# A change to a kernel

A Trainium2 kernel in raw Bass. Each change is traced through the code before it is run; then its result is given, and at the end why.

## The inputs

From the reference program:

~~~python
kernel_name = 'mk_adj_ffn_d1_adj_r2_adc160'
_drawn_inputs = setup_inputs
def setup_inputs(seed: int=0):
    np.random.seed(seed)
    _w = jnp.asarray
    def _rec_inputs():
        import jax
        import jax.numpy as jnp
        _gk = jax.random.key(seed)
        x = -0.0005207 + 1.001 * jax.random.normal(jax.random.fold_in(_gk, 1), (2048, 256), jnp.float32)
        _a = jax.random.bernoulli(jax.random.fold_in(_gk, 2), 0.00390625, (2048, 2048))
        adj = _a.astype(jnp.int32)
        return (x, adj)
    x, adj = _rec_inputs()
    def _L0_gnn_setup():
        import jax, jax.numpy as jnp
        import numpy as np
        HEAD_SIZE = 8
        QK_DIM = 256
        V_DIM = 256
        N = 2048
        ATT_DIM = QK_DIM // HEAD_SIZE
        SCALE = ATT_DIM ** (-0.5)
        NEG_FILL = jnp.float32(-9000000000000000.0)
        key = jax.random.key(seed)
        k1, k2, k3, k4 = jax.random.split(key, 4)
        x1 = jax.random.normal(k1, (N, QK_DIM), dtype=jnp.float32)
        x2 = jax.random.normal(k2, (N, QK_DIM), dtype=jnp.float32)
        v = jax.random.normal(k3, (N, V_DIM), dtype=jnp.float32)
        adj = jax.random.randint(k4, (N, N), 0, 2, dtype=jnp.int32)
        return {'x1': x1, 'x2': x2, 'v': v, 'adj': adj}
    _L0_gnn_all = _L0_gnn_setup()
    _L0_gnn_in = {k: v for k, v in _L0_gnn_all.items() if k in ('x2', 'v')}
    del _L0_gnn_all
    def _L0_ffn_setup():
        import jax, jax.numpy as jnp
        import numpy as np
        TOP_K = 2
        key = jax.random.key(seed)
        ks = jax.random.split(key, 7)
        B, S, D = (4, 2048, 256)
        E, H = (16, 4 * 256)
        s_in = 1.0 / np.sqrt(D)
        s_h = 1.0 / np.sqrt(H)
        return {'x': jax.random.normal(ks[0], (B, S, D), dtype=jnp.float32), 'Wg': jax.random.normal(ks[1], (D, E), dtype=jnp.float32) * s_in, 'bg': jnp.zeros((E,), dtype=jnp.float32), 'W1': jax.random.normal(ks[2], (E, D, H), dtype=jnp.float32) * s_in, 'b1': jnp.zeros((E, H), dtype=jnp.float32), 'W2': jax.random.normal(ks[3], (E, H, D), dtype=jnp.float32) * s_h, 'b2': jnp.zeros((E, D), dtype=jnp.float32)}
    _L0_ffn_all = _L0_ffn_setup()
    _L0_ffn_in = {k: v for k, v in _L0_ffn_all.items() if k in ('Wg', 'bg', 'W1', 'b1', 'W2', 'b2')}
    del _L0_ffn_all
    return {'x': x, 'adj': adj, 'L0_gnn_x2': _L0_gnn_in['x2'], 'L0_gnn_v': _L0_gnn_in['v'], 'L0_ffn_Wg': _L0_ffn_in['Wg'], 'L0_ffn_bg': _L0_ffn_in['bg'], 'L0_ffn_W1': _L0_ffn_in['W1'], 'L0_ffn_b1': _L0_ffn_in['b1'], 'L0_ffn_W2': _L0_ffn_in['W2'], 'L0_ffn_b2': _L0_ffn_in['b2']}
def setup_inputs(seed=0):
    import zlib
    import numpy as np
    out = dict(_drawn_inputs(seed))
    spreads = {'L0_ffn_bg': (0.0, 0.1), 'L0_ffn_b1': (0.0, 0.1), 'L0_ffn_b2': (0.0, 0.1)}
    factors = {}
    for name, (base, spread) in spreads.items():
        noise = np.random.default_rng([zlib.crc32(name.encode()), seed]).standard_normal(out[name].shape)
        drawn = base * np.exp(spread * noise) if base else spread * noise
        out[name] = jnp.asarray(drawn.astype(out[name].dtype))
    for name, factor in factors.items():
        out[name] = (out[name] * factor).astype(out[name].dtype)
    return out
~~~

## The kernel

This version passes the check below. Parts that the changes do not touch are left out, as marked.

~~~python
import math
from collections import namedtuple
from contextlib import ExitStack
import concourse.bass as bass
from concourse import mybir
F32, F32R, BF16, I32, U32 = mybir.dt.float32, mybir.dt.float32r, mybir.dt.bfloat16, mybir.dt.int32, mybir.dt.uint32
ALU = mybir.AluOpType
ACT = mybir.ActivationFunctionType
AX = mybir.AxisListType
Shared = namedtuple("Shared", "place banks ident ones ahead scattered t_done s_done pv_done x1_out")
KEYS_AT, SCORES_AT, PROBS_AT, VALUES_AT, ARENA = 0, 65536, 98304, 163840, 180224
Programs = namedtuple("Programs", "sync gpsimd scalar vector tensor")
def attention_stage(nc, ctx, shared, experts, x, adj, x2, v, wg, bg, x1, slots_x, first_rows, region):
    ident, ones, ahead, scattered = shared.ident, shared.ones, shared.ahead, shared.scattered
    t_done, s_done, pv_done, x1_out = shared.t_done, shared.s_done, shared.pv_done, shared.x1_out
    E = wg.shape[1]
    TOPK = 2
    N, D = x.shape
    H = 8
    DH = D // H
    P = 128
    NT = N // P
    KS = 3 * DH
    HALF = N // 2
    BANK = 512
    GRP = N // BANK
    BPG = BANK // P
    BATCH = 4
    SM = 4
    SCALE = DH ** -0.5
    MASKED = 9000000000000000.0
    EPS = 1e-5
    x_t = x.rearrange("(t p) d -> t p d", p=P)
# ... lines 34 to 39 left out
    DC = D // P
    REGION = region
    WIDTH = slots_x.shape[1]
    ID, WT = D, D + 1
    def sb(name, shape, dt):
        return ctx.enter_context(nc.sbuf_tensor(name, shape, dt))
    def sem(name):
        return ctx.enter_context(nc.semaphore(name))
    keysT = shared.place("keysT", [KS, H, N], F32R, KEYS_AT)
    scores = shared.place("scores", [P, SM, N], F32, SCORES_AT)
    probsT = shared.place("probsT", [P, H, NT, P], F32, PROBS_AT)
# ... lines 51 to 57 stand in the diff
    x_res = sb("x_res", [P, D], F32)
    att = sb("att", [P, D], F32)
# ... lines 60 to 65 left out
    nscale = sb("nscale", [P, NT], F32)
    stats = x1_sb[:, 0:6 * NT].rearrange("p (t c) -> p t c", c=6)
    veps, rstd, newton = (x1_sb[:, (6 + i) * NT:(7 + i) * NT] for i in range(3))
    wg_sb = sb("wg_sb", [P, DC, E], F32)
    bg_bc = sb("bg_bc", [P, E], F32)
    before = sb("before", [P, P], BF16)
    iota_e = sb("iota_e", [P, E], F32)
    y_mid = sb("y_mid", [P, D], F32)
    y_row = sb("y_row", [P, TOPK, WIDTH], F32)
    pad_id = sb("pad_id", [P, 1], F32)
    row_id = sb("row_id", [P, 1], F32)
# ... lines 77 to 83 stand in the diff
    y_veps, y_rstd, y_newton = (y_small[:, i:i + 1] for i in range(3))
    y_bits = sb("y_bits", [P, 1], I32)
# ... lines 86 to 88 left out
    top_at = sb("top_at", [P, TOPK], F32)
    pos = xn[:, TOPK * E:TOPK * E + E]
    at12 = xn[:, 0:TOPK * E].rearrange("p (k e) -> p k e", e=E)
# ... lines 92 to 97 left out
    x2_all = scores[:, 0:2, :].rearrange("p a n -> p (a n)").rearrange("p (t d) -> p t d", d=D)
    k_nat = [scores[:, 2 + i // 2, i % 2 * HALF:i % 2 * HALF + H * KS].rearrange("p (h c d) -> p h c d", c=3, d=DH)
             .bitcast(F32R) for i in range(4)]
    s_ps, t_ps, (o_ps, a_ps) = shared.banks[0:2], shared.banks[2:4], shared.banks[4:6]
    x_in, v_in, pads_ready, padded = sem("x_in"), sem("v_in"), sem("pads_ready"), sem("padded")
    pad_step, ids_ready = sem("pad_step"), sem("ids_ready")
    x2_in = [sem(f"x2_in{i}") for i in range(4)]
    ident_zero, ident_ready = sem("ident_zero"), sem("ident_ready")
    k_hi, k_split, k_tr, k_dve, k_act = sem("k_hi"), sem("k_split"), sem("k_tr"), sem("k_dve"), sem("k_act")
    ln_step, ln_ready = sem("ln_step"), sem("ln_ready")
# ... lines 108 to 114 stand in the diff
    den_ready, att_ready, x1_ready = sem("den_ready"), sem("att_ready"), sem("x1_ready")
    wg_in, stats_step, stats_ready = sem("wg_in"), sem("stats_step"), sem("stats_ready")
    route_step, pool_waited, row_normed = sem("route_step"), sem("pool_waited"), sem("row_normed")
    yT_done, yT_ev, lg_done, lg_ready = sem("yT_done"), sem("yT_ev"), sem("lg_done"), sem("lg_ready")
    picked, ranked, ranks_ready, slots_found = sem("picked"), sem("ranked"), sem("ranks_ready"), sem("slots_found")
    lg_step, centred = sem("lg_step"), sem("centred")
    diff_ready, ediff_ready, wt_step, wt_ready = sem("diff_ready"), sem("ediff_ready"), sem("wt_step"), sem("wt_ready")
# ... lines 122 to 127 stand in the diff
    WT_SUM, POS, AHEAD, WT_FIRST, CHOSEN, WT_SECOND, SLOTS = 21, 22, 23, 24, 26, 27, 28
    def routed(r, what):
        return SLOTS * (r - FAST) + what
    last_small = sb("last_small", [P, 2, 4], F32)
    last_of = sb("last_of", [P, 2, TOPK], U32)
    last_pos = sb("last_pos", [P, E], F32)
    last_chosen = sb("last_chosen", [P, TOPK, E], F32)
# ... lines 135 to 141 stand in the diff
    def copied(groups, it, h, g=GRP - 1):
        return (it * H + h) * len(groups) + sum(1 for i in groups if i <= g)
    FIRST, MID, LAST, DRAIN = range(4)
    def back(phase, it, h, d):
        if phase == FIRST and h < d or phase == DRAIN and h >= d:
            return None
        return (it, h - d) if h >= d else (it - 1, h - d + H)
    def wait(eng, s, value):
        if not isinstance(value, int) or value > 0:
            eng.wait_ge(s, value)
    def tiles(step):
        step(FIRST, 0, 0)
        for it in range(1, NT - 1):
            step(MID, it, it % 2)
        step(LAST, NT - 1, 1)
    def to_route(it):
        return None if isinstance(it, int) and it < 2 else it - 2
# ... lines 159 to 169 left out
    def sync(sp):
        sp.dma_start(x2_all[:, 0:4, :], x2_p[:, 0:4, :]).then_inc(x2_in[0], 16)
        sp.dma_start(x_q[:, :], x_t[0]).then_inc(xq_in, 16)
        for i in range(1, 4):
            sp.dma_start(x2_all[:, 4 * i:4 * i + 4, :], x2_p[:, 4 * i:4 * i + 4, :]).then_inc(x2_in[i], 16)
# ... lines 175 to 177 left out
        experts.load_biases(sp)
        sp.dma_start(bg_bc[:, :], bg.rearrange("(a e) -> a e", a=1).to_broadcast([P, E])).then_inc(wg_in, 16)
        def pad_regions():
            sp.wait_ge(pads_ready, 1)
            for e in range(E):
                row = e * REGION
                whole = first_rows // P * P
                sp.dma_start(slots_x[row:row + whole, :].rearrange("(c p) w -> p c w", p=P),
                             pad_row.unsqueeze(1).to_broadcast([P, whole // P, WIDTH])).then_inc(padded, 16)
                sp.dma_start(slots_x[row + whole:row + first_rows, :], pad_row[0:first_rows - whole, :]).then_inc(padded, 16)
        def tile(phase, it, odd):
            if phase in (FIRST, MID):
                wait(sp, xn_done, it + 1)
                sp.dma_start(x_q[:, :], x_t[it + 1]).then_inc(xq_in, 16)
            if phase != FIRST:
                wait(sp, x1_ready, it - 1)
# ... lines 194 to 199 stand in the diff
        sp.dma_start(x_res[:, :], x_t[NT - 1]).then_inc(xr_in, 16)
        sp.wait_ge(t_done, GRP * (H * NT - 2))
        sp.wait_ge(s_done, 2 * H * NT)
        experts.load_weights(sp, 0)
        sp.wait_ge(t_done, GRP * H * NT)
        experts.load_weights(sp, 1)
        sp.wait_ge(x1_ready, NT)
        sp.dma_start(x1_t[NT - 1], x1_sb[:, :]).then_inc(x1_out, 16)
    def gpsimd(pool):
        pool.dma_start(masks[0][:, :], adj_t[0]).then_inc(adj_in, 16)
        nc.gpsimd.memset(ident[:, :], 0.0).then_inc(ident_zero, 1)
# ... lines 211 to 213 left out
        pool.wait_ge(ident_zero, 1)
        nc.gpsimd.affine_select(out=ident[:, :], in_=ident[:, :], compare_op=ALU.not_equal, fill=1.0, base=0,
# ... lines 216 to 246 stand in the diff
        nc.gpsimd.memset(y_row[:, :, WT + 1:WIDTH], 0.0)
        nc.gpsimd.iota(row_id[:, :], pattern=[[0, 1]], base=0, channel_multiplier=1, allow_small_or_imprecise_dtypes=True)
# ... lines 249 to 290 left out
        def scatter(r):
# ... lines 292 to 300 left out
            pool.sem_inc(slots_found, 1)
# ... lines 302 to 304 left out
            pool.sem_inc(pool_waited, 1)
            for k in range(TOPK):
                pool.indirect_dma_start(out=slots_x[:, :], out_offset=bass.IndirectOffsetOnAxis(ap=slot_of[:, k:k + 1], axis=0),
                                        in_=y_row[:, k, :], in_offset=None).then_inc(scattered, 16)
        def tile(phase, it, odd):
            r = to_route(it)
# ... lines 311 to 316 stand in the diff
                pick_experts(r)
            if phase != FIRST:
                wait(pool, xr_in, 16 * it)
                wait(pool, att_ready, it)
                wait(pool, x1_out, 16 * (it - 1))
                nc.gpsimd.tensor_tensor(out=x1_sb[:, :], in0=att[:, :], in1=x_res[:, :], op=ALU.add).then_inc(x1_ready, 1)
            if r is not None:
                scatter(r)
        def last_rows_of(r):
            i = r - FAST
            rows, rstd_at = last_rows[i], last_small[:, i, 1:2]
            pool.wait_ge(last_step, routed(r, RSTD))
            if i == 0:
                pool.wait_ge(scattered, 16 * TOPK * r)
            else:
                pool.wait_ge(pads_zero, 1)
            pool.sem_inc(pool_waited, 1)
            row_at = row_id if i == 0 else last_row_id
            nc.gpsimd.tensor_copy(rows[:, :, ID:ID + 1].bitcast(I32), row_at[:, :].unsqueeze(1).to_broadcast([P, TOPK, 1])
                                  ).then_inc(ids_ready, 1)
            tt(rows[:, 0, 0:D], last_mid[i][:, :], rstd_at.to_broadcast([P, D]), ALU.mult)
            tt(rows[:, 1, 0:D], last_mid[i][:, :], rstd_at.to_broadcast([P, D]), ALU.mult).then_inc(row_normed, 1)
        def last_scatter(r):
            i = r - FAST
# ... lines 341 to 343 left out
            pool.sem_inc(pool_waited, 1)
            for k in range(TOPK):
# ... lines 346 to 352 stand in the diff
        last_rows_of(NT - 2)
        last_scatter(NT - 2)
        experts.clear_rows(pool)
        last_rows_of(NT - 1)
        last_scatter(NT - 1)
# ... lines 358 to 374 stand in the diff
            act.wait_ge(x2_in[q], 16)
            for t in keys_of(q):
                key_high(t)
                if t - 2 in ACT_KEYS:
# ... lines 379 to 391 stand in the diff
                if two is not None and not (phase == FIRST and h == 2):
                    copy_group(*two, 0)
                    copy_group(*two, 1)
                prev = back(phase, it, h, 1)
                if prev is not None:
# ... lines 397 to 399 left out
                    nc.scalar.activation(buf, buf, ACT.Exp, bias=row_min[:, 1, g % 4:g % 4 + 1], scale=-1.0,
                                         accum_out=row_sum[:, bass.ds(t * H + g, 1)]).then_inc(exp_done, 1)
                if phase == FIRST and h == 1:
                    copy_group(it, 0, 0)
                    copy_group(it, 0, 1)
                if h == 6 and to_route(it) is not None:
                    weigh(to_route(it))
# ... lines 407 to 419 stand in the diff
            wait(act, t_done, GRP * (H * t + g) + grp + 1)
            if not (isinstance(t, int) and t == 0):
                act.wait_ge(pv_done, 2 * t - 1 + g // BATCH)
            nc.scalar.copy(probsT[:, g, BPG * grp:BPG * grp + BPG, :],
# ... lines 424 to 448 left out
    def vector(dve):
# ... lines 450 to 464 left out
        def inverse_root(at, step):
            var, root, new = veps[:, at], rstd[:, at], newton[:, at]
            if step == 0:
                ln(nc.vector.tensor_scalar(var, mean_var[:, at, 1], EPS, None, ALU.add))
                ln(nc.vector.tensor_scalar(new.bitcast(I32), var.bitcast(I32), 1, None, ALU.logical_shift_right))
                ln(nc.vector.tensor_scalar(root.bitcast(I32), new.bitcast(I32), -1.0, float(0x5f3759df), ALU.mult, ALU.add))
                return
            ln(nc.vector.tensor_tensor(new, root, root, ALU.mult))
            ln(nc.vector.tensor_tensor(new, new, var, ALU.mult))
            ln(nc.vector.tensor_scalar(new, new, -0.5, 1.5, ALU.mult, ALU.add))
            ln(nc.vector.tensor_tensor(root, root, new, ALU.mult))
            if step == 3:
                nc.vector.tensor_scalar(nscale[:, at], root, -SCALE, None, ALU.mult).then_inc(ln_ready, 1)
# ... lines 478 to 480 left out
        for step in range(2):
            inverse_root(slice(0, 1), step)
        counted = 1
        for t in range(NT):
# ... lines 485 to 491 left out
            if t in LN_AT:
                if counted == 1:
                    dve.wait_ge(x_in, 16)
                for i in range(counted, counted + LN_STEP):
# ... lines 496 to 501 stand in the diff
        def find_stats(r, step):
            if step == 0:
# ... lines 504 to 506 left out
            dve.wait_ge(stats_step, 4 * r + step if step < 3 else 4 * r + step - 1)
            if step == 1:
                wait(dve, row_normed, r)
                dve.sem_inc(dve_waited, 1)
                nc.vector.bn_aggr(out=y_mv[:, :], in_=y_stats[:, :]).then_inc(stats_step, 1)
            elif step == 2:
                wait(dve, yT_done, r)
                dve.sem_inc(dve_waited, 1)
                nc.vector.tensor_scalar(y_mid[:, :], x1_sb[:, :], y_mv[:, 0:1], None, ALU.subtract).then_inc(centred, 1)
# ... lines 516 to 573 left out
        def tile(phase, it, odd):
            for h in range(H):
# ... lines 576 to 586 left out
                if phase != DRAIN:
                    dve.wait_ge(s_done, 2 * u + 2)
                    dve.wait_ge(mask_done, 2 * it + 2)
                    dve.wait_ge(first_min, u + 1)
                    dve.sem_inc(dve_waited, 1)
                    dve.sem_inc(dve_waited, 1)
# ... lines 593 to 596 left out
                if phase == FIRST and h == 1:
                    for i in range(1, NT):
# ... lines 599 to 607 stand in the diff
                    slot_free(dve, t, g)
                    if phase == FIRST and g == H - 1 or phase == MID and isinstance(it, int) and it == 1 and g == H - 1:
                        dve.wait_ge(padded, 16 * 2 * E)
                    copy_group(t, g, 2)
                if phase != FIRST and h == 7:
                    dve.wait_ge(exp_done, H * it)
                    wait(dve, att_ready, it - 1)
                    nc.vector.reciprocal(r_den[:, :], row_sum[:, bass.ds((it - 1) * H, H)]).then_inc(den_ready, 1)
# ... lines 616 to 618 left out
                    nc.vector.tensor_tensor(att[:, :].rearrange("p (h d) -> p h d", d=DH),
                                            a_ps[:, 0:D].rearrange("p (h d) -> p h d", d=DH),
                                            r_den[:, :].unsqueeze(2).to_broadcast([P, H, DH]), ALU.mult).then_inc(att_ready, 1)
# ... lines 622 to 626 left out
                if phase != FIRST and h in (1, 5):
# ... lines 628 to 630 left out
                    nc.vector.tensor_copy(out=outT[:, h // BATCH, :], in_=o_ps[:, 0:P]).then_inc(outT_ev, 1)
        def after(r, what):
            dve.wait_ge(last_step, routed(r, what))
            dve.sem_inc(dve_waited, 1)
        def last_stats(r):
            i = r - FAST
            var = last_small[:, i, 0:1]
# ... lines 638 to 641 left out
            if i == 0:
# ... lines 643 to 649 stand in the diff
        def last_root(r):
            i = r - FAST
            var, root, new, half = (last_small[:, i, c:c + 1] for c in range(4))
            after(r, VEPS)
            nc.vector.tensor_scalar(y_bits[:, :], var.bitcast(I32), 1, None, ALU.logical_shift_right).then_inc(last_step, 1)
            nc.vector.tensor_scalar(half, var, -0.5, None, ALU.mult).then_inc(last_step, 1)
# ... lines 656 to 670 left out
        def last_picks(r):
# ... lines 672 to 674 left out
            nc.vector.scalar_tensor_tensor(out=lg[:, :], in0=a_ps[:, DC * P:DC * P + E], scalar=last_small[:, i, 1:2], in1=bg_bc[:, :],
                                           op0=ALU.mult, op1=ALU.add).then_inc(last_step, 1)
# ... lines 677 to 680 left out
            nc.vector.tensor_tensor(diff[:, :], top8[:, 1:2], top8[:, 0:1], ALU.subtract).then_inc(last_step, 1)
            after(r, AT)
            nc.vector.tensor_copy(top_at[:, :], top8_at[:, 0:TOPK]).then_inc(last_step, 1)
            dve.wait_ge(slots_found, FAST)
            after(r, AT_FP)
            for k in range(TOPK):
                nc.vector.tensor_scalar(pick[:, k, :], iota_e[:, :], top_at[:, k:k + 1], None, ALU.is_equal).then_inc(last_step, 1)
# ... lines 688 to 705 stand in the diff
            for k in range(TOPK):
                nc.vector.tensor_tensor_reduce(out=last_chosen[:, k, :], in0=pick[:, k, :], in1=last_pos[:, :], scale=1.0, scalar=0.0,
                                               op0=ALU.mult, op1=ALU.add, accum_out=last_fp[:, k:k + 1]).then_inc(last_step, 1)
            after(r, WT_FIRST)
            nc.vector.tensor_tensor(rows[:, 1, WT:WT + 1], ediff[:, :], rows[:, 0, WT:WT + 1], ALU.mult).then_inc(last_step, 1)
# ... lines 711 to 716 left out
        def copy_out(half):
            dve.wait_ge(pv_done, 2 * NT - 1 + half)
            dve.wait_ge(o_tr, NT - 1)
            nc.vector.tensor_copy(out=outT[:, half, :], in_=o_ps[:, 0:P]).then_inc(outT_ev, 1)
# ... lines 721 to 728 left out
        dve.wait_ge(exp_done, H * NT)
# ... lines 730 to 735 stand in the diff
        nc.vector.tensor_tensor(att[:, :].rearrange("p (h d) -> p h d", d=DH), a_ps[:, 0:D].rearrange("p (h d) -> p h d", d=DH),
                                r_den[:, :].unsqueeze(2).to_broadcast([P, H, DH]), ALU.mult).then_inc(att_ready, 1)
        dve.wait_ge(att_ready, NT)
# ... lines 739 to 741 left out
        last_stats(NT - 1)
# ... lines 743 to 772 stand in the diff
                    keys_copied(pe, NT - 1)
            else:
                wait(pe, row_ready, u)
            for c in range(HALF // BANK):
                m = half * HALF + c * BANK
                last = nc.tensor.matmul(s_ps[half][:, c * BANK:c * BANK + BANK], queriesT[:, h, :], keysT[:, h, m:m + BANK],
                                        start=True, stop=True)
            last.then_inc(s_done, 1)
# ... lines 781 to 794 left out
        def value_products(t, half, quarter, last=False):
# ... lines 796 to 814 left out
        def transpose_rows(r, queries):
            pe.wait_ge(centred, r + 1)
            pe.wait_ge(q_ev, queries)
            pe.wait_ge(att_ready, r + 1)
            if isinstance(r, int) and r > FAST:
                pe.wait_ge(last_step, routed(r - 1, AHEAD))
            else:
                wait(pe, ranks_ready, r)
            mid = last_mid[max(r - FAST, 0)] if isinstance(r, int) else y_mid
            for k in range(DC):
                last = nc.tensor.transpose(a_ps[:, k * P:k * P + P], mid[:, k * P:k * P + P], ident[:, :])
            last.then_inc(yT_done, 1)
# ... lines 827 to 834 left out
        def rank(r):
            if isinstance(r, int) and r >= FAST:
                pe.wait_ge(last_step, routed(r, PICKS))
            else:
                pe.wait_ge(picked, r + 1)
                pe.wait_ge(lg_step, 3 * r + 1)
            nc.tensor.matmul(a_ps[:, DC * P:DC * P + E], before[:, :], picks[:, :], start=True, stop=True)
# ... lines 842 to 848 stand in the diff
                last = nc.tensor.transpose(a_ps[:, half * P:half * P + P], outT[:, half, :], ident[:, :])
            last.then_inc(o_tr, 1)
        pe.wait_ge(ident_ready, 1)
        for q in range(4):
            for t in keys_of(q):
# ... lines 854 to 856 left out
                for h in range(H):
                    last = nc.tensor.transpose(s_ps[t % 2][0:KS, h * P:h * P + P],
# ... lines 859 to 865 stand in the diff
            for h in range(H):
                ahead = phase in (FIRST, MID) or phase == LAST and h < H - 1
                nxt = (it, h + 1) if h < H - 1 else (it + 1, 0)
                prev = back(phase, it, h, 2)
                if prev is not None and not (phase == FIRST and h == 2):
# ... lines 871 to 875 left out
                products = phase == DRAIN and h < 6 or phase == MID or phase == LAST or phase == FIRST and h >= 6
                t, half = (it, 0) if h >= 6 else (it - 1, 0 if h < 2 else 1)
                if products:
                    value_products(t, half, (h - 6) % 4)
                if prev is not None:
# ... lines 881 to 895 stand in the diff
        tiles(tile)
        last = NT - 1
# ... lines 898 to 904 stand in the diff
        transpose_probs(last, H - 1, 0)
        transpose_probs(last, H - 1, 1)
# ... lines 907 to 918 stand in the diff
FirstSteps = namedtuple("FirstSteps", "load_biases load_weights split_up_high split_up_low order_consts clear_rows")
def expert_stage(nc, ctx, shared, x1, w1, b1, w2, b2, slots_x, block_rows, region):
    ahead, scattered, ident2 = shared.ahead, shared.scattered, shared.ident
    pv_done, x1_out = shared.pv_done, shared.x1_out
    N, D = x1.shape
    E, _, HID = w1.shape
    P = 128
    NT = N // P
    TOPK = 2
    B = block_rows
    DC = D // P
    HC = HID // P
    BANK = 512
    WIDTH = slots_x.shape[1]
# ... lines 933 to 936 left out
    SORTED = E - FIXED
# ... lines 938 to 942 left out
    PIECES = 2
# ... lines 944 to 958 left out
    def sb(name, shape, dt):
        return ctx.enter_context(nc.sbuf_tensor(name, shape, dt))
    def sem(name):
        return ctx.enter_context(nc.semaphore(f"expert_{name}"))
    def carve(at, *tensors):
        parts = []
        for name, rows, shape, dt in tensors:
# ... lines 966 to 1003 left out
    turn = sb("turn", [1, SORTED], F32)
# ... lines 1005 to 1013 left out
    step, table_ready, pool_waited = sem("step"), sem("table_ready"), sem("pool_waited2")
# ... lines 1015 to 1022 left out
    def wait(eng, s, value):
        if not isinstance(value, int) or value > 0:
            eng.wait_ge(s, value)
# ... lines 1026 to 1084 left out
    def split_up_low(dve, k):
        up_low(dve, 0, 0, k)
# ... lines 1087 to 1183 left out
    def scalar(act):
# ... lines 1185 to 1208 left out
        def add_weighted(s, i, written):
            parts = pieces(s if isinstance(s, int) else E)
            for q, (_, rows) in enumerate(parts):
                act.wait_ge(yb_done, written + len(parts))
                act.wait_ge(meta_done, s + 1)
                half = q // 2 * D
# ... lines 1215 to 1219 left out
        for piece in range(PIECES):
# ... lines 1221 to 1224 left out
        experts = {}
# ... lines 1226 to 1244 left out
        for q, (_, rows) in enumerate(pieces(E - 1)):
# ... lines 1246 to 1261 left out
    def vector(dve):
# ... lines 1263 to 1319 left out
        def down_low(s, i, piece):
            n = W2C // PIECES
            cols = slice(W1C + piece * n, W1C + piece * n + n)
            dve.wait_ge(w2_hi, PIECES * s + piece + 1)
            tt(w_lo[:, i, cols], w_raw[:, i, cols], w_hi[:, i, cols].bitcast(F32), ALU.subtract).then_inc(w2_lo, 1)
        def x_low(s, i):
            n = columns(s)
            for k in range(DC):
                dve.wait_ge(x_hi, DC * s + k + 1)
                tt(xT_lo[:, i, k, 0:n], xt_ps[k][:, 0:n], xT_hi[:, i, k, 0:n].bitcast(F32), ALU.subtract).then_inc(x_lo, 1)
        def split_hidden(s, i, c):
# ... lines 1331 to 1335 left out
            tt(hT_lo[:, i, c, 0:n], hid[:, c % 2, 0:n], hT_hi[:, i, c, 0:n].bitcast(F32), ALU.subtract).then_inc(h_lo, 1)
        order_experts()
        dve.wait_ge(b_tr, 1)
        nc.vector.tensor_copy(out=b1T[:, :], in_=yT_ps[0][:, 0:E * HC])
# ... lines 1340 to 1348 stand in the diff
                if c in (1, 2) and s > 0:
                    down_low(s, s % 2, c - 1)
# ... lines 1351 to 1383 left out
    def tensor(pe):
# ... lines 1385 to 1388 left out
        def transpose_rows(s, i, loaded):
            pe.wait_ge(sx_in[i], loaded)
            wait(pe, x_lo, DC * s)
            for k in range(DC):
                for q, (at, _) in enumerate(pieces(s if isinstance(s, int) else E)):
                    last = nc.tensor.transpose(xt_ps[k][:, at:at + P], x_in[:, i, q, k * P:k * P + P], ident2[:, :])
                last.then_inc(xt_done, 1)
        def up(s, i, c):
# ... lines 1397 to 1401 left out
            for t, (w, x, k) in enumerate(terms):
                at = k * HID + c * P
# ... lines 1404 to 1406 left out
        def down(s, i, c):
# ... lines 1408 to 1414 left out
            for k in range(DC):
                for t, (w, x) in enumerate(((w_hi, hT_hi), (w_hi, hT_lo), (w_lo, hT_hi))):
                    at = W1C + c * D + k * P
# ... lines 1418 to 1458 left out
def layer(nc, x, adj, x2, v, wg, bg, w1, b1, w2, b2, out):
    P = 128
    N, D = x.shape
    E = w1.shape[0]
    rows = 5 * P // 2
    region = N + rows
    slots_x = nc.dram_tensor("slots_x", [E * region, D + 4], F32).ap()
    ctx = ExitStack()
    with ctx:
        def sb(name, shape, dt):
            return ctx.enter_context(nc.sbuf_tensor(name, shape, dt))
        def sem(name):
            return ctx.enter_context(nc.semaphore(name))
# ... lines 1472 to 1476 left out
        shared = Shared(place, banks, sb("ident", [P, P], F32), sb("ones", [P, P], BF16),
                        sb("ahead", [P, E], F32), sem("scattered"), sem("t_done"), sem("s_done"), sem("pv_done"), sem("x1_out"))
        first, experts = expert_stage(nc, ctx, shared, out, w1, b1, w2, b2, slots_x, rows, region)
# ... lines 1480 to 1516 left out
~~~

## The check

Each version is built for the chip and then run in the instruction-level simulator with its race detector on. The run must end, and the outputs must be finite and agree with the reference within bounds. A version can fail by a data race, a semaphore race, a deadlock, NaN or inf, wrong values, a read of memory that it has not written, or a refusal by the build. The simulator fills memory that was never written with NaN and refuses most reads of bytes that still belong to an earlier tile. The race detector takes semaphore waits and drains, with what follows from them, as order. Queue order serves between TensorE's matmuls and transposes, except in the row-tile case below; on another engine it does not order a compute instruction's write after an earlier compute instruction's read, whatever the distance. It also counts as data races, when nothing orders them, two engines on one PSUM bank and 32-partition quadrant, reads included; two matmuls from different row tiles of one tiling mode into one bank and quadrant; and two Pool instructions in which different Q7 cores both read or both write the same 16 partitions, the cores being counted from each operand's start partition. A wait on an engine's compute instruction covers its earlier compute instructions. Most reads of SBUF or PSUM bytes last written under another tensor's name are refused, padding included.

## Change 1, to the kernel above

~~~diff
--- before.py
+++ after.py
@@ -51,7 +51,9 @@
     values = shared.place("values", [P, NT, D], F32, VALUES_AT)
     masks = [sb(f"mask{i}", [P, N], BF16) for i in range(2)]
     queriesT = sb("queriesT", [KS, H, P], F32R)
-    q_nat = sb("q_nat", [P, H, 3, DH], F32R)
+    q_both = sb("q_both", [P, 2 * BANK], F32R)
+    q_nat = q_both[:, 0:BANK].rearrange("p (i s c d) -> p i s c d", s=2, c=2, d=DH)
+    q_held = q_both[:, BANK:2 * BANK]
     x_q = sb("x_q", [P, D], F32)
     x_mid = sb("x_mid", [P, D], F32)
     xn = sb("xn", [P, D], F32)
@@ -77,7 +79,7 @@
     ediff = sb("ediff", [P, 1], F32)
     wt_sum = sb("wt_sum", [P, 1], F32)
     diff = sb("diff", [P, 1], F32)
-    yT = sb("yT", [P, DC * P], F32)
+    yT = q_both[:, 2 * BANK - DC * P:2 * BANK].bitcast(F32)
     y_stats = sb("y_stats", [P, 6], F32)
     y_mv = sb("y_mv", [P, 2], F32)
     y_small = sb("y_small", [P, 8], F32)
@@ -108,7 +110,8 @@
     adj_in, xq_in, xr_in = sem("adj_in"), sem("xq_in"), sem("xr_in")
     mask_done, dve_waited = sem("mask_done"), sem("dve_waited")
     xn_done, hi_done, q_split = sem("xn_done"), sem("hi_done"), sem("q_split")
-    q_tr, q_ev = sem("q_tr"), sem("q_ev")
+    q_tr, q_ev, q_dup = sem("q_tr"), sem("q_ev"), sem("q_dup")
+    q_in = [sem(f"q_in{i}") for i in range(2)]
     first_min, row_ready, exp_done = sem("first_min"), sem("row_ready"), sem("exp_done")
     dve_ev, act_ev = sem("dve_ev"), sem("act_ev")
     outT_ev, o_tr = sem("outT_ev"), sem("o_tr")
@@ -122,6 +125,7 @@
     consts_ready = sem("consts_ready")
     last_step, last_id, pads_zero = sem("last_step"), sem("last_id"), sem("pads_zero")
     root_done = sem("root_done")
+    seeded, root_step = sem("seeded"), sem("root_step")
     FAST = NT - 2
     STATS, AGGR, VEPS, BITS, HALVED, SEED = range(1, 7)
     RSTD, LOGITS, TOP, AT, DIFF, AT_FP, PICK, PICKS = 12, 13, 14, 15, 16, 17, 19, 20
@@ -135,7 +139,7 @@
     last_fp = sb("last_fp", [P, TOPK], F32)
     last_row_id = sb("last_row_id", [P, 1], F32)
     last_mid = (y_mid, x_mid)
-    last_rows = (y_row, q_nat[:, :, :, :].rearrange("p h c d -> p (h c d)")[:, 0:TOPK * WIDTH].bitcast(F32)
+    last_rows = (y_row, q_both[:, 0:TOPK * WIDTH].bitcast(F32)
                  .rearrange("p (k w) -> p k w", w=WIDTH))
     DVE_GROUPS = (2,)
     ACT_GROUPS = (0, 1, 3)
@@ -192,8 +196,20 @@
             if phase != FIRST:
                 wait(sp, x1_ready, it - 1)
                 sp.dma_start(x_res[:, :], x_t[it - 1]).then_inc(xr_in, 16)
+            if phase in (FIRST, MID):
+                place_queries(it + 1)
+            if phase != FIRST:
                 wait(sp, x1_ready, it)
                 sp.dma_start(x1_t[it - 1], x1_sb[:, :]).then_inc(x1_out, 16)
+        def place_queries(t):
+            sp.wait_ge(q_ev, 3 + t)
+            for half in range(2):
+                if half:
+                    sp.wait_ge(s_done, 2 * H * t)
+                at, heads = 2 * DH * half, slice(BATCH * half, BATCH * half + BATCH)
+                held = q_held.rearrange("p (h n) -> p h n", n=P)
+                sp.dma_start(queriesT[0:2 * DH, heads, :], held[at:at + 2 * DH, :, :]).then_inc(q_in[half], 16)
+                sp.dma_start(queriesT[2 * DH:KS, heads, :], held[at:at + DH, :, :]).then_inc(q_in[half], 16)
         pad_regions()
         tiles(tile)
         sp.wait_ge(x1_ready, NT - 1)
@@ -216,31 +232,46 @@
                                 pattern=[[-1, P]], channel_multiplier=1).then_inc(ident_ready, 1)
         pool.wait_ge(pad_step, 1)
         nc.gpsimd.tensor_copy(pad_row[:, ID:ID + 1].bitcast(I32), pad_id[:, :]).then_inc(pads_ready, 1)
+        def other_roots():
+            at = slice(1, NT)
+            var, root, new = veps[:, at], rstd[:, at], newton[:, at]
+            pool.wait_ge(seeded, 1)
+            for turn in range(3):
+                nc.gpsimd.tensor_tensor(new, root, root, ALU.mult).then_inc(root_step, 1)
+                pool.wait_ge(root_step, 4 * turn + 1)
+                nc.gpsimd.tensor_tensor(new, new, var, ALU.mult).then_inc(root_step, 1)
+                pool.wait_ge(root_step, 4 * turn + 2)
+                nc.gpsimd.tensor_scalar(new, new, -0.5, 1.5, ALU.mult, ALU.add).then_inc(root_step, 1)
+                pool.wait_ge(root_step, 4 * turn + 3)
+                nc.gpsimd.tensor_tensor(root, root, new, ALU.mult).then_inc(root_step, 1)
+                pool.wait_ge(root_step, 4 * turn + 4)
+            nc.gpsimd.tensor_scalar(nscale[:, at], root, -SCALE, None, ALU.mult).then_inc(ln_ready, 1)
         def split_queries(t):
             wait(pool, xq_in, 16 * t + 16)
             if isinstance(t, int) and t < 2:
                 pool.wait_ge(ln_ready, t + 1)
-            wait(pool, q_split, t)
+            wait(pool, q_split, 2 * t)
             row = [P, D]
             nc.gpsimd.tensor_tensor(out=x_mid[:, :], in0=x_q[:, :], in1=mean_var[:, bass.ds(t, 1), 0].to_broadcast(row),
                                     op=ALU.subtract).then_inc(xn_done, 1)
             wait(pool, xn_done, t + 1)
-            wait(pool, q_tr, 2 * t)
+            wait(pool, q_tr, t)
             scale = nscale[:, bass.ds(t, 1)].to_broadcast(row)
             nc.gpsimd.tensor_tensor(out=xn[:, :], in0=x_mid[:, :], in1=scale, op=ALU.mult)
-            for c in range(2):
-                nc.gpsimd.tensor_tensor(out=q_nat[:, :, c, :], in0=x_mid[:, :].rearrange("p (h d) -> p h d", d=DH),
-                                        in1=nscale[:, bass.ds(t, 1)].unsqueeze(2).to_broadcast([P, H, DH]),
+            for s in range(2):
+                nc.gpsimd.tensor_tensor(out=q_nat[:, :, s, 0, :], in0=x_mid[:, s * P:s * P + P].rearrange("p (i d) -> p i d", d=DH),
+                                        in1=nscale[:, bass.ds(t, 1)].unsqueeze(2).to_broadcast([P, BATCH, DH]),
                                         op=ALU.mult).then_inc(hi_done, 1)
             wait(pool, hi_done, 2 * t + 2)
-            nc.gpsimd.tensor_tensor(out=q_nat[:, :, 2, :], in0=xn[:, :].rearrange("p (h d) -> p h d", d=DH),
-                                    in1=q_nat[:, :, 0, :].bitcast(F32), op=ALU.subtract).then_inc(q_split, 1)
+            for s in range(2):
+                nc.gpsimd.tensor_tensor(out=q_nat[:, :, s, 1, :], in0=xn[:, s * P:s * P + P].rearrange("p (i d) -> p i d", d=DH),
+                                        in1=q_nat[:, :, s, 0, :].bitcast(F32), op=ALU.subtract).then_inc(q_split, 1)
         for q in range(4):
             if q == 2:
                 split_queries(0)
             for t in keys_of(q):
                 pool.wait_ge(k_hi, 2 * t + 2)
-                nc.gpsimd.tensor_tensor(out=k_nat[t % 4][:, :, 1, :], in0=x2_all[:, t, :].rearrange("p (h d) -> p h d", d=DH),
+                nc.gpsimd.tensor_tensor(out=k_nat[t % 4][:, :, 2, :], in0=x2_all[:, t, :].rearrange("p (h d) -> p h d", d=DH),
                                         in1=k_nat[t % 4][:, :, 0, :].bitcast(F32), op=ALU.subtract).then_inc(k_split, 1)
         nc.gpsimd.memset(ones[:, :], 1.0)
         nc.gpsimd.memset(before[:, :], 1.0).then_inc(route_step, 1)
@@ -311,6 +342,8 @@
             if phase in (FIRST, MID):
                 wait(pool, row_ready, H * it)
                 pool.dma_start(masks[1 - odd][:, :], adj_t[it + 1]).then_inc(adj_in, 16)
+                if phase == FIRST:
+                    other_roots()
                 split_queries(it + 1)
             if r is not None:
                 normalise(r)
@@ -346,7 +379,8 @@
                 pool.indirect_dma_start(out=slots_x[:, :], out_offset=bass.IndirectOffsetOnAxis(ap=last_of[:, i, k:k + 1], axis=0),
                                         in_=last_rows[i][:, k, :], in_offset=None).then_inc(scattered, 16)
         tiles(tile)
-        pool.wait_ge(q_tr, 2 * NT)
+        pool.wait_ge(q_tr, NT)
+        pool.wait_ge(q_in[1], 32 * (NT - 1))
         nc.gpsimd.memset(last_rows[1][:, :, WT + 1:WIDTH], 0.0).then_inc(pads_zero, 1)
         ts(last_row_id[:, :], row_id[:, :], float(P), None, ALU.add).then_inc(last_id, 1)
         pool.wait_ge(last_id, 1)
@@ -358,17 +392,23 @@
     def scalar(act):
         def key_high(t):
             wait(act, k_tr, t - 3)
-            for c in (0, 2):
+            for c in (0, 1):
                 nc.scalar.copy(k_nat[t % 4][:, :, c, :], x2_all[:, t, :].rearrange("p (h d) -> p h d", d=DH)).then_inc(k_hi, 1)
         def copy_keys(t):
             act.wait_ge(k_tr, t + 1)
             nc.scalar.copy(keysT[:, :, t * P:t * P + P], s_ps[t % 2][0:KS, :].rearrange("p (h n) -> p h n", n=P)
                            ).then_inc(k_act, 1)
-        def copy_queries(t, half):
-            wait(act, q_tr, 2 * t + half + 1)
-            wait(act, s_done, 2 * (H * (t - 1) + BATCH * half + BATCH))
-            nc.scalar.copy(queriesT[:, BATCH * half:BATCH * half + BATCH, :],
-                           a_ps[0:KS, :].rearrange("p (h n) -> p h n", n=P)).then_inc(q_ev, 1)
+        def first_queries(half):
+            act.wait_ge(q_tr, 1)
+            at = 2 * DH * half
+            nc.scalar.copy(queriesT[0:2 * DH, BATCH * half:BATCH * half + BATCH, :],
+                           a_ps[at:at + 2 * DH, :].rearrange("p (h n) -> p h n", n=P)).then_inc(q_ev, 1)
+            if half:
+                nc.scalar.copy(queriesT[2 * DH:KS, BATCH:H, :], a_ps[at:at + DH, :].rearrange("p (h n) -> p h n", n=P)
+                               ).then_inc(q_ev, 1)
+        def hold_queries(t):
+            act.wait_ge(q_tr, t + 1)
+            nc.scalar.copy(q_held, a_ps[:, :]).then_inc(q_ev, 1)
         act.wait_ge(ident_ready, 1)
         nc.scalar.activation(ediff[:, :], ident[:, 0:1], ACT.Exp)
         for q in range(4):
@@ -379,13 +419,13 @@
                     copy_keys(t - 2)
         if NT - 2 in ACT_KEYS:
             copy_keys(NT - 2)
-        copy_queries(0, 0)
+        first_queries(0)
         if NT - 1 in ACT_KEYS:
             copy_keys(NT - 1)
         def tile(phase, it, odd):
             for h in range(H):
-                if phase in (FIRST, MID, LAST) and h == 1:
-                    copy_queries(it, 1)
+                if phase == FIRST and h == 1:
+                    first_queries(1)
                 if h == 3 and to_route(it) is not None:
                     copy_rows(to_route(it))
                 two = back(phase, it, h, 2)
@@ -407,13 +447,14 @@
                 if two is not None:
                     copy_group(*two, 3)
                 if phase in (FIRST, MID) and h == 5:
-                    copy_queries(it + 1, 0)
+                    hold_queries(it + 1)
         def weigh(r):
             act.wait_ge(diff_ready, r + 1)
             wait(act, wt_ready, r)
             nc.scalar.activation(ediff[:, :], diff[:, :], ACT.Exp).then_inc(ediff_ready, 1)
         def copy_rows(r):
             act.wait_ge(yT_done, r + 1)
+            act.wait_ge(q_in[1], 32 * min(r + 2, NT - 1))
             wait(act, lg_done, r)
             nc.scalar.copy(yT[:, :], a_ps[:, 0:DC * P]).then_inc(yT_ev, 1)
         def copy_group(t, g, grp):
@@ -496,6 +537,9 @@
                     last = nc.vector.bn_stats(out=stats[:, i, :], in_=x_all[:, i, :])
                 counted += LN_STEP
         ln(last)
+        dve.wait_ge(q_tr, 1)
+        nc.vector.tensor_copy(out=queriesT[2 * DH:KS, 0:BATCH, :], in_=a_ps[0:DH, :].rearrange("p (h n) -> p h n", n=P)
+                              ).then_inc(q_dup, 1)
         def slot_free(eng, t, g):
             if not (isinstance(t, int) and t == 0):
                 eng.wait_ge(pv_done, 2 * t - 1 + g // BATCH)
@@ -599,9 +643,7 @@
                         last = nc.vector.bn_aggr(out=mean_var[:, i, :], in_=stats[:, i, :])
                     ln(last)
                     inverse_root(slice(1, NT), 0)
-                if phase == FIRST and h in (2, 3):
-                    for step in ((1,), (2, 3))[h - 2]:
-                        inverse_root(slice(1, NT), step)
+                    dve.sem_inc(seeded, 1)
                 prev = back(phase, it, h, 2)
                 if prev is not None:
                     t, g = prev
@@ -643,7 +685,7 @@
                 dve.wait_ge(row_normed, r)
                 dve.wait_ge(yT_done, r)
             else:
-                dve.wait_ge(q_split, NT)
+                dve.wait_ge(q_split, 2 * NT)
             after(r, AGGR)
             nc.vector.tensor_scalar(last_mid[i][:, :], x1_sb[:, :], y_mv[:, 0:1], None, ALU.subtract).then_inc(centred, 1)
             nc.vector.tensor_scalar(var, y_mv[:, 1:2], EPS, None, ALU.add).then_inc(last_step, 1)
@@ -688,18 +730,17 @@
             after(r, PICK)
             nc.vector.tensor_tensor(picks[:, :], pick[:, 0, :], pick[:, 1, :], ALU.add).then_inc(last_step, 1)
         def last_slots(r):
-            i = r - FAST
-            rows = last_rows[i]
             dve.wait_ge(ediff_ready, r + 1)
             dve.sem_inc(dve_waited, 1)
             nc.vector.tensor_scalar(wt_sum[:, :], ediff[:, :], 1.0, None, ALU.add).then_inc(last_step, 1)
-            if i == 0:
-                experts.split_up_low(dve, 0)
             dve.wait_ge(ranked, r + 1)
             dve.sem_inc(dve_waited, 1)
             nc.vector.tensor_tensor(last_pos[:, :], a_ps[:, DC * P:DC * P + E], ahead[:, :], ALU.add).then_inc(last_step, 1)
             after(r, POS)
             nc.vector.tensor_tensor(ahead[:, :], ahead[:, :], a_ps[:, DC * P + E:DC * P + 2 * E], ALU.add).then_inc(last_step, 1)
+        def last_slot_numbers(r):
+            i = r - FAST
+            rows = last_rows[i]
             dve.wait_ge(ids_ready, r + 1)
             after(r, WT_SUM)
             nc.vector.reciprocal(rows[:, 0, WT:WT + 1], wt_sum[:, :]).then_inc(last_step, 1)
@@ -730,6 +771,7 @@
         nc.vector.reciprocal(r_den[:, :], row_sum[:, (NT - 1) * H:NT * H]).then_inc(den_ready, 1)
         last_slots(NT - 2)
         copy_out(1)
+        last_slot_numbers(NT - 2)
         dve.wait_ge(den_ready, NT)
         dve.wait_ge(o_tr, NT)
         dve.wait_ge(x1_ready, NT - 1)
@@ -743,30 +785,30 @@
         last_root_by_table(NT - 1)
         last_picks(NT - 1)
         last_slots(NT - 1)
+        last_slot_numbers(NT - 1)
+        experts.split_up_low(dve, 0)
         experts.split_up_low(dve, 1)
         dve.wait_ge(last_step, routed(NT - 1, SLOTS))
     def tensor(pe):
-        def transpose_queries(t, half):
-            pe.wait_ge(q_split, t + 1)
-            pe.wait_ge(hi_done, 2 * t + 2)
-            if half == 0:
-                wait(pe, q_ev, 2 * t)
-                if to_route(t - 1) is not None:
-                    pe.wait_ge(lg_step, 3 * (t - 3) + 1)
-            else:
-                wait(pe, att_ready, t - 1)
-                if to_route(t - 1) is not None:
-                    pe.wait_ge(ranks_ready, t - 2)
-                pe.wait_ge(q_ev, 2 * t + 1)
+        def transpose_queries(t):
+            pe.wait_ge(q_split, 2 * t + 2)
+            if to_route(t - 1) is not None:
+                pe.wait_ge(lg_step, 3 * (t - 3) + 1)
+            wait(pe, q_ev, 2 + t if t else 0)
             for i in range(BATCH):
-                last = nc.tensor.transpose(a_ps[0:KS, i * P:i * P + P],
-                                           q_nat[:, BATCH * half + i, :, :].bitcast(F32).rearrange("p c d -> p (c d)"),
-                                           ident[:, :])
+                last = nc.tensor.transpose(a_ps[:, i * P:i * P + P],
+                                           q_nat[:, i, :, :, :].bitcast(F32).rearrange("p s c d -> p (s c d)"), ident[:, :])
             last.then_inc(q_tr, 1)
         def score(t, h, half):
             u = H * t + h
             if half == 0:
-                pe.wait_ge(q_ev, 2 * t + 1 + h // BATCH)
+                if t:
+                    pe.wait_ge(q_in[h // BATCH], 32 * t)
+                elif h < BATCH:
+                    pe.wait_ge(q_ev, 1)
+                    pe.wait_ge(q_dup, 1)
+                else:
+                    pe.wait_ge(q_ev, 3)
                 wait(pe, first_min, u)
                 if isinstance(t, int) and t == 0:
                     keys_copied(pe, NT - 2)
@@ -842,7 +884,7 @@
             nc.tensor.matmul(a_ps[:, DC * P + E:DC * P + 2 * E], ones[:, :], picks[:, :], start=True, stop=True).then_inc(ranked, 1)
         def transpose_out(phase, t):
             pe.wait_ge(outT_ev, 2 * t + 2)
-            pe.wait_ge(q_ev, 2 * NT if phase in (LAST, DRAIN) else 2 * t + 5)
+            pe.wait_ge(q_ev, 2 + NT if phase in (LAST, DRAIN) else 5 + t)
             if phase != DRAIN and to_route(t + 1) is not None:
                 rank(to_route(t + 1))
             for half in range(2):
@@ -859,7 +901,7 @@
                                                k_nat[t % 4][:, h, :, :].bitcast(F32).rearrange("p c d -> p (c d)"), ident[:, :])
                 last.then_inc(k_tr, 1)
             if q == 2:
-                transpose_queries(0, 0)
+                transpose_queries(0)
         score(0, 0, 0)
         score(0, 0, 1)
         def tile(phase, it, odd):
@@ -881,15 +923,13 @@
                     transpose_probs(*prev, 2)
                     transpose_probs(*prev, 3)
                 if h == 2 and to_route(it) is not None:
-                    transpose_rows(to_route(it), 2 * NT if phase == DRAIN else 2 * it + 2)
+                    transpose_rows(to_route(it), 3 + it)
                 if h == 3 and to_route(it) is not None:
                     find_logits(to_route(it))
                 if phase in (FIRST, MID) and h == 5:
-                    transpose_queries(it + 1, 0)
+                    transpose_queries(it + 1)
                 if phase != FIRST and h == 6:
                     transpose_out(phase, it - 1)
-                if phase != DRAIN and h == 0:
-                    transpose_queries(it, 1)
                 if ahead:
                     score(*nxt, 0)
                     score(*nxt, 1)
@@ -898,7 +938,7 @@
         transpose_probs(last, H - 2, 0)
         transpose_probs(last, H - 2, 1)
         value_products(last, 0, 2)
-        transpose_rows(last - 1, 2 * NT)
+        transpose_rows(last - 1, 2 + NT)
         transpose_probs(last, H - 2, 2)
         transpose_probs(last, H - 2, 3)
         find_logits(last - 1)
@@ -907,12 +947,11 @@
         transpose_probs(last, H - 1, 2)
         transpose_probs(last, H - 1, 3)
         value_products(last, 0, 3)
+        rank(last - 1)
         for quarter in range(4):
             value_products(last, 1, quarter, last=True)
-            if quarter == 1:
-                rank(last - 1)
         transpose_out(DRAIN, last)
-        transpose_rows(last, 2 * NT)
+        transpose_rows(last, 2 + NT)
         find_logits(last)
         rank(last)
     return Programs(sync, gpsimd, scalar, vector, tensor)
@@ -1340,9 +1379,9 @@
         nc.vector.tensor_copy(out=b2T[:, :], in_=yT_ps[1][:, 0:E * DC]).then_inc(b_ready, 1)
         for k in range(DC):
             up_low(dve, 1, 1, k)
-        for piece in range(PIECES):
-            down_low(0, 0, piece)
+        down_low(0, 0, 0)
         x_low(0, 0)
+        down_low(0, 0, 1)
         for s in range(E):
             for c in range(HC):
                 split_hidden(s, s % 2, c)
~~~

### Trace

**Step 1. Hunks in order.**
- `q_nat` becomes columns 0:512 of the new `q_both` [128, 1024] F32R; `q_held` is columns 512:1024.
- `yT` is now columns 768:1024 of `q_both`.
- Semaphores `q_dup`, `q_in[0..1]`, `seeded`, `root_step` are added.
- `last_rows[1]` is columns 0:520 of `q_both`.
- sync: `place_queries` DMAs `q_held` into `queriesT`.
- Pool: `other_roots` takes the Newton steps; `split_queries` uses a new layout and two `q_split` increments; the low part of the keys moves to slot 2.
- Scalar: `first_queries` and `hold_queries` replace `copy_queries`; `copy_rows` gains a wait.
- Vector: a copy from `a_ps` to `queriesT` with `q_dup`; root steps removed; `last_slots` split in two.
- Tensor: one four-transpose pass per row tile into `a_ps`; new counts; `rank(last - 1)` moved.
- Experts: `split_up_low` and `down_low` reordered.

**Step 2. Is the layout arithmetic right?** `q_nat[:, i, s, c, :]` has i=4, s=2, c=2, d=32, and the source `x_mid[:, s*P:s*P+P]` gives head 4s+i. The transpose of `q_nat[:, i]` is 128 by 128, so `a_ps` holds high(i) on partitions 0–31, low(i) on 32–63, high(4+i) on 64–95 and low(4+i) on 96–127. `queriesT` becomes high, low, high on its 96 rows. Keys are now high, high, low (`for c in (0, 1)` and slot 2 on Pool). The products are qh·kh + ql·kh + qh·kl, the same three terms as before. The values agree.

**Step 3. Does Pool's Newton run on finished seeds?** DVE does `inverse_root(slice(1, NT), 0)` and then `dve.sem_inc(seeded, 1)`. A bare increment proves nothing by itself. The body of `ln` is left out; it receives an instruction already issued, and consecutive calls depend on each other, so it presumably waits after each. Inside `other_roots` every result is waited for through `root_step` 1 to 12. The last write increments `ln_ready` to 2, which `split_queries(1)` awaits. All operands are SBUF, so GpSimd may take them. Nothing fails visibly here.

**Step 4. Pool's query reuse.** For t=1, `wait(pool, q_split, 2)` covers both low writes of t=0, hence the reads of `x_mid` and `xn`. `q_tr` ≥ 1 covers the transposes that read `q_nat`. For t=15 the values are 30 and 15. `hi_done` 2t+2 also covers the preceding `xn` write. These hold.

**Step 5. First queries: who reads `a_ps`, and in what order?** `transpose_queries(0)` writes all 128 partitions of the 512-column bank `a_ps`, then raises `q_tr` to 1. ScalarE, in `first_queries(0)`:

`act.wait_ge(q_tr, 1)`, then `nc.scalar.copy(queriesT[0:2 * DH, ...], a_ps[at:at + 2 * DH, :]...)` with at=0. This reads partitions 0–63, quadrants 0 and 1.

VectorE, after `ln(last)`:

`dve.wait_ge(q_tr, 1)`, then `nc.vector.tensor_copy(out=queriesT[2 * DH:KS, 0:BATCH, :], in_=a_ps[0:DH, :]...)`. This reads partitions 0–31, quadrant 0.

Both read quadrant 0 of one bank. The Trainium skill's PSUM page says two engines may not use the same bank and quadrant at once, reads against reads included, and that the hardware raises an error instead of arbitrating. The check counts such a pair too. The question is whether anything separates them.

**Step 6. Search for an edge from ScalarE's read to VectorE's.** The scalar copy increments `q_ev` to 1. VectorE's printed code before its copy has no wait on `q_ev`; only PE waits on it, in `score(0, 0, 0)`: `pe.wait_ge(q_ev, 1)` then `pe.wait_ge(q_dup, 1)`. That PE score comes after both reads, so it cannot order one before the other. Key copying offers only earlier edges: `first_queries(0)` comes after the scalar engine's `key_high` loop, and the only key work after it is `copy_keys(NT - 1)`. No PE key transpose needs that last copy, because PE has no key 16. Some vector lines before the copy are left out (450–464, 478–480, 485–491); no printed line suggests a wait there on work after `first_queries(0)`.

**Step 7. Search for the opposite edge.** VectorE's copy increments `q_dup`, and its only printed waiter is PE in `score`. ScalarE's `first_queries(0)` waits on `q_tr` alone, and its preceding `copy_keys` on `k_tr`. PE raises `k_tr` to 16 before its first wait on `q_dup`. So there is no edge this way either, and the two reads stay unordered. The old code had ScalarE make both query copies from `a_ps`, so the conflict is new. The destinations are disjoint (rows 0–63 and 64–95); the conflict is in the source bank.

**Step 8. Does the second half repeat it?** `first_queries(1)` makes two copies from partitions 64–127, both on ScalarE, at h=1 of tile 0. VectorE has no query copy there. From t=1 on, `hold_queries` is the sole query reader. `transpose_queries(1)` waits for `q_ev` ≥ 3, while PE's earlier `q_dup` wait covers VectorE's read. Those places are ordered.

**Step 9. `queriesT` through DMA.** `place_queries(1)` awaits `q_ev` ≥ 4: three first copies plus one hold. The hold follows `q_tr` 2, which PE raises at h=5 of tile 0, after scores of heads 0–3, so half 0 may overwrite them. Half 1 awaits `s_done` ≥ 16, all scores of tile 0. Each half's two DMAs together give 32, and `score` waits for 32t. At t=15 that is 480. The next tile's DMA can start only after the previous wait has passed, through PE and `hold_queries`, so the counts are not mixed.

**Step 10. `yT` inside `q_held`.** `copy_rows(0)` in tile 2 awaits `q_in[1]` ≥ 64. It does not await `q_in[0]`, but `yT_done` comes from PE after `score(2, 0, 0)`, which awaited `q_in[0]` ≥ 64. `hold_queries(3)` awaits a `q_tr` that PE raises after `find_logits(0)`, so it cannot overwrite `yT` early.

**Step 11. `last_rows[1]` overlaps `q_held` columns 512–519.** Pool awaits `q_tr` 16 and `q_in[1]` 480. The half-0 DMA of t=15 is covered otherwise: Pool's `att_ready` ≥ 15 in tile 15 follows VectorE waits on scores of tile 15, which awaited `q_in[0]` ≥ 480. The overlap is safe.

**Step 12. Counts at the end.** `q_ev` totals 3+15=18, equal to `2 + NT`; `transpose_out` in tile 1 awaits 5, reached by `hold_queries(2)`. `q_split` totals 32. No deadlock appears from these.

**Step 13. Weighing.** The remaining traced places close, except for unseen helper bodies. The fault met first is the pair of `a_ps` reads in steps 5 to 7, before the first score: ScalarE and VectorE on bank `a_ps`, quadrant 0, released by the same `q_tr` value, with no printed edge between them. The forecast is a PSUM bank conflict reported as a data race.

Verdict before the run: it fails with a data race (chance of passing: 12 in 100).

### Result

The version was refused by the build.

~~~text
ValueError: only gpsimd can initiate dmas that cast (dtypes that differ, or float32r to float32r), but attempted to cast in_=AP(tensor=SBTensorHandle(name='q_both', shape=VecI64([128, 1024]), dtype=dt.float32r, base_partition=0, manual_sbuf_range=None, manual_base_name=None, donated_from=None), offset=512, ap=[[1024, 64], [128, 4], [1, 128]], const_val=None, runtime_checks=(), dep_tracking_offset=None) to out=AP(tensor=SBTensorHandle(name='queriesT', shape=VecI64([96, 8, 128]), dtype=dt.float32r, base_partition=0, manual_sbuf_range=None, manual_base_name=None, donated_from=None), offset=0, ap=[[1024, 64], [128, 4], [1, 128]], const_val=None, runtime_checks=(), dep_tracking_offset=None)
  line 214, in sync: tiles(tile)
  line 157, in tiles: step(FIRST, 0, 0)
  line 200, in tile: place_queries(it + 1)
  line 211, in place_queries: sp.dma_start(queriesT[0:2 * DH, heads, :], held[at:at + 2 * DH, :, :]).then_inc(q_in[half], 16)
~~~

## Trying a fix

The message refuses the first DMA of `place_queries`: its source is `q_both` at offset 512, 64 partitions, 4 heads, 128 columns, and its destination `queriesT`, both `float32r`. Such a pair counts as a casting DMA, which only gpsimd may issue, while this one is issued by `sp`. The change brought it in by making sync place the queries; earlier ScalarE wrote `queriesT`. The second DMA, for rows `2 * DH:KS`, has the same pair. No conversion is wanted, since ScalarE already wrote `q_held` as F32R. A repair that keeps these DMAs on the sync queue must present both sides as one dtype that is not F32R; F32 views keep the bytes and the sync queue, where a Pool DMA would move the work. Steps 5 to 7 found a separate unordered quadrant-0 read pair; VectorE's wait for `q_ev` 1 orders it too.

~~~diff
--- before.py
+++ after.py
@@ -208,7 +208,7 @@
                     sp.wait_ge(s_done, 2 * H * t)
                 at, heads = 2 * DH * half, slice(BATCH * half, BATCH * half + BATCH)
-                held = q_held.rearrange("p (h n) -> p h n", n=P)
-                sp.dma_start(queriesT[0:2 * DH, heads, :], held[at:at + 2 * DH, :, :]).then_inc(q_in[half], 16)
-                sp.dma_start(queriesT[2 * DH:KS, heads, :], held[at:at + DH, :, :]).then_inc(q_in[half], 16)
+                held = q_held.rearrange("p (h n) -> p h n", n=P).bitcast(F32)
+                sp.dma_start(queriesT[0:2 * DH, heads, :].bitcast(F32), held[at:at + 2 * DH, :, :]).then_inc(q_in[half], 16)
+                sp.dma_start(queriesT[2 * DH:KS, heads, :].bitcast(F32), held[at:at + DH, :, :]).then_inc(q_in[half], 16)
         pad_regions()
         tiles(tile)
@@ -539,4 +539,5 @@
         ln(last)
         dve.wait_ge(q_tr, 1)
+        dve.wait_ge(q_ev, 1)
         nc.vector.tensor_copy(out=queriesT[2 * DH:KS, 0:BATCH, :], in_=a_ps[0:DH, :].rearrange("p (h n) -> p h n", n=P)
                               ).then_inc(q_dup, 1)
~~~

Both DMAs become plain F32 copies with unchanged bytes, shapes and counts, so sync may issue them. The new wait needs only ScalarE's first query copy, which waits on nothing from VectorE after this point in the printed code, and later `q_ev` increments follow the counted one. The risks are a build rule that wants the F32R matmul operand produced under F32R, and a race in code that the refusal hid. They leave the result somewhat open. Chance of passing: 62 in 100.

The patched version passed the check.

The run confirms that the build accepts both copies as F32 views and that the patched version passes the check; it was not run on a chip. The views cure the refusal: ScalarE has already written `q_held` as F32R, so moving its bytes unchanged is enough. The wait for `q_ev` 1 orders the two first `a_ps` reads. No run tested that wait alone, so its need is not proven by a run.

## Why change 1 failed

The rule that decides the case is printed in the message, and the Trainium skill's DMA page agrees: a float32r source is read as float32, so a float32r destination always casts, and a casting DMA belongs to GpSimd. Before the change `queriesT` was float32r too, but ScalarE's `copy_queries` filled it and no DMA wrote it.

The trace in hindsight. Step 9 is where the trace went wrong. It followed `place_queries(1)` through `q_ev`, `s_done` and `q_in` and never asked whether the sync queue may carry that copy. Step 1 had noted that `q_both` is F32R, and the kernel prints `queriesT = sb("queriesT", [KS, H, P], F32R)`, so both dtypes and the issuing engine were in view. Step 13's claim that the remaining traced places close is false for this reason. Its ranking is wrong too: a build refusal precedes any race.

Steps 5 to 7 named another fault: ScalarE and VectorE both read quadrant 0 of `a_ps` after `q_tr` 1, with no printed order between them. The refusal kept it from being run, and the patched version orders the pair, so no run showed that race. Step 6 says that only PE waits on `q_ev`; sync's `place_queries` waits on it too, but only from count 4 on, so it does not order the two reads. Step 3 also leaned on an unseen `ln` body with "presumably waits".

To carry over. When a change adds a DMA, check both dtypes and which engine issues it: a DMA whose dtypes differ, or whose destination is float32r even with a float32r source, counts as a cast, which only GpSimd may issue. Do this before counting its semaphores.
